# A change to a kernel

A Trainium2 kernel in raw Bass. Each change is traced through the code before it is run; then its result is given, and at the end why.

## The inputs

From the reference program:

~~~python
kernel_name = 'mk_adj_ffn_d2_adj_r2_b25ad5'
~~~

The reference program's inputs, by name, type and shape:

~~~text
x: float32 [4096, 128]
adj: float32 [4096, 4096]
L0_gnn_spatial_x: float32 [4096, 128]
L0_gnn_W_f: float32 [128, 128]
L0_gnn_b_f: float32 [128]
L0_gnn_W_s: float32 [128, 128]
L0_gnn_b_s: float32 [128]
L0_gnn_W_att: float32 [256, 1]
L0_gnn_b_att: float32 [1]
L0_ffn_U_i: float32 [128, 128]
L0_ffn_V_i: float32 [128, 128]
L0_ffn_b_i: float32 [128]
L0_ffn_U_f: float32 [128, 128]
L0_ffn_V_f: float32 [128, 128]
L0_ffn_b_f: float32 [128]
L0_ffn_U_c: float32 [128, 128]
L0_ffn_V_c: float32 [128, 128]
L0_ffn_b_c: float32 [128]
L0_ffn_U_o: float32 [128, 128]
L0_ffn_V_o: float32 [128, 128]
L0_ffn_b_o: float32 [128]
L1_gnn_Wqkv: float32 [128, 384]
L1_gnn_bqkv: float32 [384]
L1_gnn_Wout: float32 [128, 128]
L1_gnn_bout: float32 [128]
L1_gnn_graph_bias: float32 [1, 1, 1]
L1_ffn_Wg: float32 [128, 8]
L1_ffn_bg: float32 [8]
L1_ffn_bias: float32 [8]
L1_ffn_W1: float32 [8, 128, 256]
L1_ffn_b1: float32 [8, 256]
L1_ffn_W2: float32 [8, 256, 128]
L1_ffn_b2: float32 [8, 128]
~~~

## The kernel

This version passes the check below. Parts that the changes do not touch are left out, as marked.

~~~python
from contextlib import ExitStack
import numpy as np
import concourse.bass as bass
from concourse import mybir
from concourse.bass import ds
F32 = mybir.dt.float32
F16 = mybir.dt.float16
U32 = mybir.dt.uint32
ALU = mybir.AluOpType
ACT = mybir.ActivationFunctionType
AX_X = mybir.AxisListType.X
P = 128
N = 4096
TILES = N // P
GROUP = 4
GROUPS = TILES // GROUP
GW = GROUP * P
EPS = 1e-5
DEG_EPS = 1e-9
MASKED = -1e9
HEADS = 4
HD = P // HEADS
SCALE = HD ** -0.5
EXPERTS = 8
HID = 256
HT = EXPERTS * HID // P
STEPS = 16
BODY = 4 * STEPS
HALF = N // 2
UT = HALF // P
PAIR = 1024
def wait_apart(eng, signal, value):
    reg = eng.to_reg(value)
    eng.wait_ge(signal, 0)
    eng.wait_ge(signal, reg)
G_LINKS, P_LINKS, M_LINKS, E_LINKS = 24, 11, 28, 24
class Chain:
    def __init__(self, eng, sem, base=0):
        self.eng, self.sem, self.base, self.n = eng, sem, base, 0
    def __call__(self, ins, apart=False):
# ... lines 41 to 46 left out
def build(nc, d, out):
    ctx = ExitStack()
    with ctx:
        def sb(name, shape, dt=F32):
            return ctx.enter_context(nc.sbuf_tensor(name, shape, dt))
        def sem(name):
            return ctx.enter_context(nc.semaphore(name))
        x = sb("x", [P, TILES, P])
        ident = sb("ident", [P, P])
        rows = sb("rows", [P, 6, P])
        gcn_w = sb("gcn_w", [P, 2, P])
        cols = sb("cols", [P, 10])
# ... lines 59 to 64 left out
        arena = sb("arena", [P, 43008])
        psum = ctx.enter_context(nc.psum_tensor("psum", [P, 8, 512], F32))
        b_f, b_s, wa_f, wa_s, b_out, b_v = (rows[:, k, :] for k in range(6))
        b_att, g_bias = cols[:, 0:1], cols[:, 1:2]
        def view(at, shape, dt=F32):
# ... lines 70 to 78 left out
        stage = view(0, [4, N])
        feat = view(16384, [TILES, 2 * P])
        hs_t = view(20480, [N])
        xn_t = view(24576, [N + BODY])
        msg_t = view(28736, [2, GW])
        cen = view(29760, [GROUP, P])
        hs_g = view(30272, [GROUP, P])
        wrk = view(30784, [GROUP, P])
        nrm = view(31296, [GROUP, P])
        scan_v = view(31808, [3, P])
        scan_u = view(32192, [3, P])
        v_res = view(32576, [3, P])
        v_hi = view(32960, [3, P], F16)
        v_lo = view(33152, [3, P], F16)
        v_nat = view(0, [TILES, P])
        q_st = view(4096, [HEADS, N], F16)
        k_st = view(12288, [HEADS, N], F16)
        prep_t = view(28736, [GW])
        h_stage = view(29248, [GW])
        prep_qk = view(32576, [2, GW])
        prep_w = view(36864, [2 * HEADS + 1, P])
# ... lines 100 to 112 left out
        dinv = sb("dinv", [P, TILES])
        st = sb("st", [P, 4, TILES])
        small = sb("small", [P, 8, GROUP])
# ... lines 116 to 119 left out
        hc = sb("hc", [P, 1])
        cell = sb("cell", [P, 1])
        h_new = sb("h_new", [P, BODY])
        tables = sb("tables", [P, 1])
        gates_of = sb("gates", [P, 2, 2])
# ... lines 125 to 140 left out
        ht_in ht_done p_rs_in p_rs_out p_ln p_xt p_xt_out p_qk p_qk32 p_hi p_split p_v p_v_out p_chain scaled
# ... lines 142 to 150 left out
        adj_t = d["adj_t"].rearrange("(b p) n -> p b n", p=P)
# ... lines 152 to 155 left out
        def over_rows(row):
            return row.unsqueeze(1).to_broadcast([P, GROUP, P])
        def over_cols(col, n=GROUP, w=P):
            return col.unsqueeze(2).to_broadcast([P, n, w])
        def tiles_of(bank):
            return psum[:, bank, :].rearrange("p (t f) -> p t f", f=P)
        V_TILES = (4, 8, 12)
        def wait_past(eng, signal, base, more):
            if not isinstance(base, int) or base + more > 0:
                eng.wait_ge(signal, base + more)
# ... lines 166 to 172 left out
        def _(e):
# ... lines 174 to 184 left out
            for k in range(4):
                e.wait_ge(s["adj_summed"], TILES - 3 + k)
                e.dma_start(stage[:, k, :].rearrange("p (b n) -> p b n", b=8),
                            adj_t[:, 8 * k:8 * k + 8, 0:GW]).then_inc(s["adj_t_in_%d" % k], 16)
            with e.Fori(1, GROUPS) as j:
                for k in range(4):
                    e.wait_ge(s["msg_done"], j * 4 + (k - 3))
                    e.dma_start(stage[:, k, :].rearrange("p (b n) -> p b n", b=8),
                                adj_t[:, 8 * k:8 * k + 8, ds(j * GW, GW)]).then_inc(s["adj_t_in_%d" % k], 16)
            e.wait_ge(s["setup"], 2)
            e.dma_start(prep_w, d["qkv_w"]).then_inc(s["prepw_in"], 16)
            e.wait_ge(s["p_qk"], GROUPS * 2 * HEADS)
            e.wait_ge(s["p_v"], GROUPS)
# ... lines 198 to 212 left out
        def centre(v, link, src, dst, tmp, mean, var, ready):
            link(v.tensor_reduce(mean, src, AX_X, ALU.add))
            link(v.tensor_scalar(mean, mean, 1.0 / P, None, ALU.mult))
            link(v.tensor_tensor(dst, src, over_cols(mean, dst.shape[1]), ALU.subtract))
            link(v.tensor_tensor(tmp, dst, dst, ALU.mult))
            link(v.tensor_reduce(var, tmp, AX_X, ALU.add))
            v.tensor_scalar(var, var, 1.0 / P, EPS, ALU.mult, ALU.add).then_inc(ready, 1)
        def rsqrt(v, link, a, root, r, t):
            link(v.reciprocal(r, root))
            link(v.tensor_tensor(t, r, r, ALU.mult))
            link(v.tensor_tensor(t, t, a, ALU.mult))
            link(v.tensor_scalar(t, t, -0.5, 1.5, ALU.mult, ALU.add))
            link(v.tensor_tensor(r, r, t, ALU.mult))
        @block.vector
        def _(v):
# ... lines 228 to 242 left out
            v.tensor_scalar(deg[:], deg[:], DEG_EPS, None, ALU.add).then_inc(s["rs_in"], 1)
            v.wait_ge(s["rs_out"], 2)
            rsqrt(v, link, deg[:], st[:, 2, :], dinv[:], st[:, 0, :])
            v.tensor_tensor(feat, feat, over_cols(dinv[:], TILES, 2 * P), ALU.mult).then_inc(s["setup"], 1)
# ... lines 247 to 251 left out
            v.memset(hc[:], 0.0).then_inc(s["scan_hc"], 1)
            v.memset(h_hi[:], 0.0).then_inc(s["scan_hi"], 1)
            v.memset(h_lo[:], 0.0).then_inc(s["scan_lo"], 1)
            v.memset(neg_one[:], -1.0).then_inc(s["setup"], 1)
            hf = cen
            with v.Fori(0, GROUPS) as j:
                link = Chain(v, s["g_chain"], j * G_LINKS)
                xg = x[:, ds(j * GROUP, GROUP), :]
                dg = over_cols(dinv[:, ds(j * GROUP, GROUP)])
                v.wait_ge(s["msg_done"], j * 4 + 4)
                v.tensor_copy(msg_t[:, 1, :], psum[:, 1, :]).then_inc(s["msg_v"], 1)
                v.wait_ge(s["h_done"], j + 1)
                for h, bank, bias in ((hf, 2, b_f), (hs_g, 3, b_s)):
                    link(v.tensor_tensor(h, tiles_of(bank), dg, ALU.mult))
                    link(v.tensor_tensor(h, h, over_rows(bias), ALU.add))
                    link(v.tensor_scalar(h, h, 0.0, None, ALU.max))
                for k, h, w in ((0, hf, wa_f), (1, hs_g, wa_s)):
                    link(v.tensor_tensor(wrk, h, over_rows(w), ALU.mult))
                    link(v.tensor_reduce(small[:, k, :], wrk, AX_X, ALU.add))
                v.tensor_tensor(small[:, 2, :], small[:, 0, :], small[:, 1, :], ALU.add).then_inc(s["gate_in"], 1)
                link(v.tensor_tensor(hf, hf, hs_g, ALU.subtract))
                link(v.tensor_tensor(xg, xg, hs_g, ALU.add))
                v.wait_ge(s["gate_out"], j + 1)
                link(v.tensor_tensor(hf, hf, over_cols(small[:, 3, :]), ALU.mult))
                link(v.tensor_tensor(xg, xg, hf, ALU.add), True)
                centre(v, link, xg, cen, wrk, small[:, 4, :], small[:, 5, :], s["rs_in"])
                v.wait_ge(s["rs_out"], j + 3)
                rsqrt(v, link, small[:, 5, :], small[:, 6, :], small[:, 7, :], small[:, 4, :])
                v.tensor_tensor(nrm, cen, over_cols(small[:, 7, :]), ALU.mult).then_inc(s["ln_done"], 1)
                assert link.n == G_LINKS
            v.wait_ge(s["ln_done"], GROUPS)
            with v.Fori(0, N // BODY) as i:
                for k in range(BODY):
                    t1 = i * BODY + (k + 1)
                    tanh_c, gates, h_k = psum[:, 5, 0:1], gates_of[:, k % 2, :], h_new[:, k:k + 1]
                    v.wait_ge(s["scan_t"], t1)
                    v.tensor_tensor(h_hi[:], gates[:, 1:2], tanh_c, ALU.mult).then_inc(s["scan_hi"], 1)
                    v.wait_ge(s["scan_hi"], t1 + 1)
                    v.scalar_tensor_tensor(h_lo[:], tanh_c, gates[:, 1:2], h_hi[:], ALU.mult, ALU.subtract
                                           ).then_inc(s["scan_lo"], 1)
                    v.scalar_tensor_tensor(cell[:], psum[:, 4 + 2 * (k % 2), 0:1], gates[:, 0:1], hc[:],
                                           ALU.mult, ALU.add)
                    v.tensor_tensor(h_k, gates[:, 1:2], tanh_c, ALU.mult).then_inc(s["scan_h"], 1)
                    v.wait_ge(s["scan_h"], t1)
                    v.tensor_tensor(hc[:], h_k, cell[:], ALU.mult).then_inc(s["scan_hc"], 1)
                v.tensor_copy(hs_t[:, ds(i * BODY, BODY)], h_new[:]).then_inc(s["scan_kept"], 1)
            v.wait_ge(s["scan_kept"], N // BODY)
            v.tensor_scalar(cols[:, 2:6], cols[:, 2:6], SCALE, None, ALU.mult).then_inc(s["scaled"], 1)
            with v.Fori(0, GROUPS) as j:
                link = Chain(v, s["p_chain"], j * P_LINKS)
                xg = x[:, ds(j * GROUP, GROUP), :]
                v.tensor_copy(h_stage, hs_t[:, ds(j * GW, GW)]).then_inc(s["ht_in"], 1)
                v.wait_ge(s["ht_done"], j + 1)
                link(v.tensor_tensor(xg, xg, tiles_of(0), ALU.add), True)
                centre(v, link, xg, cen, wrk, small[:, 4, :], small[:, 5, :], s["p_rs_in"])
                v.wait_ge(s["p_rs_out"], j + 1)
                rsqrt(v, link, small[:, 5, :], small[:, 6, :], small[:, 7, :], small[:, 4, :])
                v.tensor_tensor(nrm, cen, over_cols(small[:, 7, :]), ALU.mult).then_inc(s["p_ln"], 1)
                v.wait_ge(s["p_v"], j + 1)
                v.tensor_tensor(v_nat[:, ds(j * GROUP, GROUP), :], tiles_of(2), over_rows(b_v), ALU.add
                                ).then_inc(s["p_v_out"], 1)
                for h in range(2 * HEADS):
                    dst = (q_st if h < HEADS else k_st)[:, h % HEADS, ds(j * GW, GW)]
                    src = prep_qk[:, h % 2, :]
                    v.wait_ge(s["p_qk32"], j * 8 + h + 1)
                    v.tensor_copy(dst, src).then_inc(s["p_hi"], 1)
                    v.wait_ge(s["p_hi"], j * 8 + h + 1)
                    if h < HEADS:
                        v.tensor_tensor(dst[64:128], src[64:128], dst[64:128], ALU.subtract
                                        ).then_inc(s["p_split"], 2)
                    else:
                        for q in (32, 96):
                            v.tensor_tensor(dst[q:q + 32], src[q:q + 32], dst[q:q + 32], ALU.subtract
                                            ).then_inc(s["p_split"], 1)
                assert link.n == P_LINKS
            def bias_quarter(t, half, q):
                u = 2 * t + half
                c = bias_a[:, half, q * 512:(q + 1) * 512]
                v.wait_ge(s["masked"], u * 4 + q + 1)
                v.scalar_tensor_tensor(c, c, g_bias, mask[:, q % 2, :], ALU.mult, ALU.add
                                       ).then_inc(s["bias_ready"], 1)
# ... lines 333 to 396 left out
            v.wait_ge(s["p_split"], GROUPS * 2 * 2 * HEADS)
# ... lines 398 to 486 left out
        def _(a):
            a.wait_ge(s["rs_in"], 1)
            a.activation(st[:, 2, :], st[:, 1, :], ACT.Sqrt).then_inc(s["rs_out"], 1)
            a.wait_ge(s["rs_in"], 2)
            a.activation(st[:, 2, :], deg[:], ACT.Sqrt).then_inc(s["rs_out"], 1)
            with a.Fori(0, GROUPS) as j:
                a.wait_ge(s["msg_done"], j * 4 + 4)
                a.activation(msg_t[:, 0, :], psum[:, 0, :], ACT.Copy).then_inc(s["msg_a"], 1)
                a.wait_ge(s["gate_in"], j + 1)
                a.activation(small[:, 3, :], small[:, 2, :], ACT.Sigmoid, bias=b_att).then_inc(s["gate_out"], 1)
                a.wait_ge(s["rs_in"], j + 3)
                a.activation(small[:, 6, :], small[:, 5, :], ACT.Sqrt).then_inc(s["rs_out"], 1)
                a.wait_ge(s["xt_done"], j + 1)
                a.activation(xn_t[:, ds(j * GW, GW)], psum[:, 4, :], ACT.Copy).then_inc(s["xt_out"], 1)
            a.wait_ge(s["setup"], 2)
            with a.Fori(0, N // BODY) as i:
                a.activation(tables[:], neg_one[:], ACT.Sigmoid)
                for k in range(BODY):
                    t1 = i * BODY + (k + 1)
                    gates = gates_of[:, k % 2, :]
                    gate_g = psum[:, 4 + 2 * (k % 2), 0:1]
# ... lines 508 to 510 left out
                    a.activation(gate_g, psum[:, 2 + bank, c:c + 1], ACT.Tanh)
                    a.wait_ge(s["scan_z"], t1)
                    a.activation(gates, psum[:, bank, c:c + STEPS + 1:STEPS], ACT.Sigmoid).then_inc(s["scan_io"], 1)
                    a.wait_ge(s["scan_io"], t1)
                    a.wait_ge(s["scan_hc"], t1)
                    a.activation(psum[:, 5, 0:1], gate_g, ACT.Tanh, bias=hc[:, 0:1], scale=gates[:, 0:1]
                                 ).then_inc(s["scan_t"], 1)
            a.wait_ge(s["scaled"], 1)
            with a.Fori(0, GROUPS) as j:
                a.wait_ge(s["p_rs_in"], j + 1)
                a.activation(small[:, 6, :], small[:, 5, :], ACT.Sqrt).then_inc(s["p_rs_out"], 1)
                a.wait_ge(s["p_xt"], j + 1)
                a.activation(prep_t, psum[:, 1, :], ACT.Copy).then_inc(s["p_xt_out"], 1)
                for h in range(2 * HEADS):
                    a.wait_ge(s["p_qk"], j * 8 + h + 1)
                    if h > 1:
                        a.wait_ge(s["p_split"], j * 4 * HEADS + 2 * (h - 1))
                    a.activation(prep_qk[:, h % 2, :], psum[:, 3 + h % 2, :], ACT.Identity,
                                 bias=cols[:, 2 + h:3 + h], scale=SCALE if h < HEADS else 1.0
                                 ).then_inc(s["p_qk32"], 1)
            def evacuate_a(u, g):
                a.wait_ge(s["tp_done"], u * UT + g + 1)
                wait_past(a, s["pv_done"], u * UT, g - 3)
                a.activation(p_t[:, g % 4, :], psum[:, 4 + g % 2, :], ACT.Copy).then_inc(s["ev_act"], 1)
# ... lines 535 to 597 left out
        def _(pe):
            pe.wait_ge(s["consts_in"], 16 * len(consts))
            pe.wait_ge(s["setup"], 1)
            with pe.Fori(0, GROUPS) as j:
                for k in range(4):
                    pe.wait_ge(s["adj_t_in_%d" % k], (j + 1) * 16)
                    for b in range(8):
                        m = 8 * k + b
                        for f in range(2):
                            mm = pe.matmul(psum[:, f, :], feat[:, m, f * P:(f + 1) * P],
                                           stage[:, k, b * GW:(b + 1) * GW], start=(m == 0), stop=(m == TILES - 1))
                    mm.then_inc(s["msg_done"], 1)
                pe.wait_ge(s["msg_a"], j + 1)
                pe.wait_ge(s["msg_v"], j + 1)
                for f in range(2):
                    for t in range(GROUP):
                        mm = pe.matmul(psum[:, 2 + f, t * P:(t + 1) * P], msg_t[:, f, t * P:(t + 1) * P],
                                       gcn_w[:, f, :], start=True, stop=True)
                mm.then_inc(s["h_done"], 1)
                pe.wait_ge(s["ln_done"], j + 1)
                for t in range(GROUP):
                    mm = pe.transpose(psum[:, 4, t * P:(t + 1) * P], nrm[:, t, :], ident[:])
                mm.then_inc(s["xt_done"], 1)
            def gate_sums(bank, g):
                return psum[:, bank, g * STEPS:(g + 1) * STEPS] if g < 2 else psum[:, 2 + bank, 0:STEPS]
            def inputs_of(bank, at, k):
                g = k // 2
                dst = gate_sums(bank, g)
                if k % 2 == 0:
                    pe.matmul(dst, scan_u[:, g, :], xn_t[:, ds(at, STEPS)], start=(g != 1), stop=False,
                              skip_group_check=True)
                else:
                    pe.matmul(dst, scan_b[:, g, :], ones[:], start=False, stop=False, skip_group_check=True)
            pe.wait_ge(s["setup"], 2)
            pe.wait_ge(s["xt_out"], GROUPS)
            for k in range(6):
                inputs_of(0, 0, k)
            with pe.Fori(0, N // BODY) as i:
# ... lines 636 to 651 left out
            pe.wait_ge(s["scan_kept"], N // BODY)
            pe.wait_ge(s["prepw_in"], 16)
            with pe.Fori(0, GROUPS) as j:
                pe.wait_ge(s["ht_in"], j + 1)
                for t in range(GROUP):
                    mm = pe.transpose(psum[:, 0, t * P:(t + 1) * P], h_stage[:, t * P:(t + 1) * P], ident[:])
                mm.then_inc(s["ht_done"], 1)
                pe.wait_ge(s["p_ln"], j + 1)
                for t in range(GROUP):
                    mm = pe.transpose(psum[:, 1, t * P:(t + 1) * P], nrm[:, t, :], ident[:])
                mm.then_inc(s["p_xt"], 1)
                pe.wait_ge(s["p_xt_out"], j + 1)
                for t in range(GROUP):
                    mm = pe.matmul(psum[:, 2, t * P:(t + 1) * P], prep_t[:, t * P:(t + 1) * P],
                                   prep_w[:, 2 * HEADS, :], start=True, stop=True)
                mm.then_inc(s["p_v"], 1)
                for h in range(2 * HEADS):
                    if h > 1:
                        pe.wait_ge(s["p_qk32"], j * 8 + (h - 1))
                    pe.matmul(psum[:, 3 + h % 2, :], prep_w[:, h, :], prep_t, start=True, stop=True
                              ).then_inc(s["p_qk"], 1)
            def scores(u, t, half, h, q):
                n = 8 * half + 2 * h + q
                wait_past(pe, s["ttr_done"], t * 16, n - 1)
                for c in range(2):
                    at = half * HALF + q * PAIR + c * 512
                    mm = pe.matmul(psum[:, 2 * q + c, :], q_st[:, h, ds(t * P, P)], k_st[:, h, at:at + 512],
                                   start=True, stop=True)
                mm.then_inc(s["qk_done"], 1)
# ... lines 681 to 708 left out
            def column(u, half, g):
                transposes(u, half, g)
                if g >= 2:
                    values(u, half, g - 2)
# ... lines 713 to 742 left out
            pe.wait_ge(s["p_split"], GROUPS * 4 * HEADS)
            pe.wait_ge(s["p_v_out"], GROUPS)
# ... lines 745 to 802 left out
def kernel(x, adj, L0_gnn_spatial_x, L0_gnn_W_f, L0_gnn_b_f, L0_gnn_W_s, L0_gnn_b_s, L0_gnn_W_att,
# ... lines 804 to 811 left out
    def per_head(w):
        return [np.tile(w[..., h * HD:(h + 1) * HD], 4) for h in range(HEADS)]
# ... lines 814 to 841 left out
    d = {k: nc.dram_tensor("in_" + k, v.shape, F32, kind="ExternalInput").ap() for k, v in arrays.items()}
    out = nc.dram_tensor("out", (N, P), F32, kind="ExternalOutput").ap()
# ... lines 844 to 846 left out
~~~

## The check

Each version is built for the chip and then run in the instruction-level simulator with its race detector on. The run must end, and the outputs must be finite and agree with the reference within bounds. A version can fail by a data race, a semaphore race, a deadlock, NaN or inf, wrong values, a read of memory that it has not written, or a refusal by the build. The simulator fills memory that was never written with NaN and refuses most reads of bytes that still belong to an earlier tile. The race detector takes semaphore waits and drains, with what follows from them, as order. Queue order serves between TensorE's matmuls and transposes, except in the row-tile case below; on another engine it does not order a compute instruction's write after an earlier compute instruction's read, whatever the distance. It also counts as data races, when nothing orders them, two engines on one PSUM bank and 32-partition quadrant, reads included; two matmuls from different row tiles of one tiling mode into one bank and quadrant; and two Pool instructions in which different Q7 cores both read or both write the same 16 partitions, the cores being counted from each operand's start partition. A wait on an engine's compute instruction covers its earlier compute instructions. Most reads of SBUF or PSUM bytes last written under another tensor's name are refused, padding included.

## Change 1, to the kernel above

~~~diff
--- before.py
+++ after.py
@@ -5,6 +5,7 @@
 from concourse.bass import ds
 F32 = mybir.dt.float32
 F16 = mybir.dt.float16
+I32 = mybir.dt.int32
 U32 = mybir.dt.uint32
 ALU = mybir.AluOpType
 ACT = mybir.ActivationFunctionType
@@ -25,7 +26,7 @@
 HID = 256
 HT = EXPERTS * HID // P
 STEPS = 16
-BODY = 4 * STEPS
+BODY = P
 HALF = N // 2
 UT = HALF // P
 PAIR = 1024
@@ -33,7 +34,21 @@
     reg = eng.to_reg(value)
     eng.wait_ge(signal, 0)
     eng.wait_ge(signal, reg)
-G_LINKS, P_LINKS, M_LINKS, E_LINKS = 24, 11, 28, 24
+G_LINKS, M_LINKS, E_LINKS = 24, 28, 24
+SG_LINKS, SP_LINKS = 27, 40
+AHEAD = GROUP
+G_BODIES = TILES - AHEAD
+class Steps:
+    def __init__(self, eng, sem, base):
+        self.eng, self.sem, self.base, self.n = eng, sem, base, 0
+    def __call__(self, op, *args, apart=False, **kw):
+        if self.n:
+            if apart:
+                wait_apart(self.eng, self.sem, self.base + self.n)
+            else:
+                self.eng.wait_ge(self.sem, self.base + self.n)
+        self.n += 1
+        return op(*args, **kw).then_inc(self.sem, 1)
 class Chain:
     def __init__(self, eng, sem, base=0):
         self.eng, self.sem, self.base, self.n = eng, sem, base, 0
@@ -77,26 +92,30 @@
                 ap = ap.rearrange("p (a b c) -> p a b c", a=shape[0], b=shape[1])
             return ap
         stage = view(0, [4, N])
-        feat = view(16384, [TILES, 2 * P])
-        hs_t = view(20480, [N])
-        xn_t = view(24576, [N + BODY])
-        msg_t = view(28736, [2, GW])
-        cen = view(29760, [GROUP, P])
-        hs_g = view(30272, [GROUP, P])
-        wrk = view(30784, [GROUP, P])
-        nrm = view(31296, [GROUP, P])
-        scan_v = view(31808, [3, P])
-        scan_u = view(32192, [3, P])
-        v_res = view(32576, [3, P])
-        v_hi = view(32960, [3, P], F16)
-        v_lo = view(33152, [3, P], F16)
+        feat = view(20480, [TILES, 2 * P])
+        msg_t = view(28672, [2, GW])
+        cen = view(29696, [GROUP, P])
+        hs_g = view(30208, [GROUP, P])
+        wrk = view(30720, [GROUP, P])
+        nrm = view(31232, [GROUP, P])
+        stage_s = view(28672, [N])
+        xn_t = view(32768, [N + STEPS])
+        prep_w = view(36880, [2 * HEADS + 1, P])
+        prep_t = view(38032, [P])
+        prep_qk = view(38160, [2, P])
+        s_msg_t = view(38416, [2, P])
+        s_h = view(38672, [2, P])
+        s_wrk = view(38928, [2, P])
+        s_cen = view(39184, [P])
+        s_nrm = view(39312, [P])
+        scan_v = view(39440, [3, P])
+        scan_u = view(39824, [3, P])
+        v_res = view(40208, [3, P])
+        v_hi = view(40592, [3, P], F16)
+        v_lo = view(40784, [3, P], F16)
         v_nat = view(0, [TILES, P])
         q_st = view(4096, [HEADS, N], F16)
         k_st = view(12288, [HEADS, N], F16)
-        prep_t = view(28736, [GW])
-        h_stage = view(29248, [GW])
-        prep_qk = view(32576, [2, GW])
-        prep_w = view(36864, [2 * HEADS + 1, P])
         score = view(20480, [2, HEADS, HALF])
         bias_a = view(36864, [2, HALF])
         p_t = view(40960, [4, GW])
@@ -120,6 +139,8 @@
         hc = sb("hc", [P, 1])
         cell = sb("cell", [P, 1])
         h_new = sb("h_new", [P, BODY])
+        h_prev = sb("h_prev", [P, BODY])
+        s_col = sb("s_col", [P, 12])
         tables = sb("tables", [P, 1])
         gates_of = sb("gates", [P, 2, 2])
         mx = sb("mx", [P, HEADS, 2])
@@ -138,7 +159,8 @@
         adj_t_in_0 adj_t_in_1 adj_t_in_2 adj_t_in_3 msg_done msg_a msg_v h_done
         gate_in gate_out rs_in rs_out ln_done xt_done xt_out g_chain s_chain s2_chain
         setup scan_z scan_zg scan_kept scan_io scan_t scan_hi scan_lo scan_h scan_hc
-        ht_in ht_done p_rs_in p_rs_out p_ln p_xt p_xt_out p_qk p_qk32 p_hi p_split p_v p_v_out p_chain scaled
+        sg_adj_in sg_msg sg_msg_t sg_w sg_gate_out sg_xt sg_xt_out side_g
+        sp_ht sp_xt sp_xt_out sp_v sp_qk sp_qk32 side_p scaled
         prepw_in bias_in_0 bias_in_1 masked bias_ready qk_done ttr_done nm_done exp_done tp_done ev_act ev_dve pv_done
         o_out y_done y0_out y_used fac_in fac_out f_chain c_chain tile_done
         m_rs_in m_rs_out m_ln m_xt m_xt_out m_lg m_ex_in m_ex_out m_comb m_ct m_ct_out m_chain
@@ -186,15 +208,15 @@
                 e.wait_ge(s["adj_summed"], TILES - 3 + k)
                 e.dma_start(stage[:, k, :].rearrange("p (b n) -> p b n", b=8),
                             adj_t[:, 8 * k:8 * k + 8, 0:GW]).then_inc(s["adj_t_in_%d" % k], 16)
-            with e.Fori(1, GROUPS) as j:
-                for k in range(4):
-                    e.wait_ge(s["msg_done"], j * 4 + (k - 3))
-                    e.dma_start(stage[:, k, :].rearrange("p (b n) -> p b n", b=8),
-                                adj_t[:, 8 * k:8 * k + 8, ds(j * GW, GW)]).then_inc(s["adj_t_in_%d" % k], 16)
-            e.wait_ge(s["setup"], 2)
             e.dma_start(prep_w, d["qkv_w"]).then_inc(s["prepw_in"], 16)
-            e.wait_ge(s["p_qk"], GROUPS * 2 * HEADS)
-            e.wait_ge(s["p_v"], GROUPS)
+            e.wait_ge(s["xt_done"], 1)
+            e.dma_start(stage_s.rearrange("p (b n) -> p b n", b=TILES), adj_t[:, :, AHEAD * P:(AHEAD + 1) * P]
+                        ).then_inc(s["sg_adj_in"], 16)
+            with e.Fori(1, G_BODIES) as i:
+                e.wait_ge(s["sg_msg"], i)
+                e.dma_start(stage_s.rearrange("p (b n) -> p b n", b=TILES), adj_t[:, :, ds((i + AHEAD) * P, P)]
+                            ).then_inc(s["sg_adj_in"], 16)
+            e.wait_ge(s["side_p"], TILES * SP_LINKS)
             for k in range(2):
                 e.dma_start(bias_a[:, k, :], adj_rows[:, 0, k * HALF:(k + 1) * HALF]).then_inc(s["bias_in_%d" % k], 16)
             with e.Fori(1, TILES) as t:
@@ -249,81 +271,151 @@
             link(v.tensor_copy(v_lo, v_res))
             link(v.memset(ones[:], 1.0))
             link(v.memset(xn_t[:, N:], 0.0))
+            v.tensor_scalar(cols[:, 2:6], cols[:, 2:6], SCALE, None, ALU.mult).then_inc(s["scaled"], 1)
             v.memset(hc[:], 0.0).then_inc(s["scan_hc"], 1)
             v.memset(h_hi[:], 0.0).then_inc(s["scan_hi"], 1)
             v.memset(h_lo[:], 0.0).then_inc(s["scan_lo"], 1)
             v.memset(neg_one[:], -1.0).then_inc(s["setup"], 1)
             hf = cen
-            with v.Fori(0, GROUPS) as j:
-                link = Chain(v, s["g_chain"], j * G_LINKS)
-                xg = x[:, ds(j * GROUP, GROUP), :]
-                dg = over_cols(dinv[:, ds(j * GROUP, GROUP)])
-                v.wait_ge(s["msg_done"], j * 4 + 4)
-                v.tensor_copy(msg_t[:, 1, :], psum[:, 1, :]).then_inc(s["msg_v"], 1)
-                v.wait_ge(s["h_done"], j + 1)
-                for h, bank, bias in ((hf, 2, b_f), (hs_g, 3, b_s)):
-                    link(v.tensor_tensor(h, tiles_of(bank), dg, ALU.mult))
-                    link(v.tensor_tensor(h, h, over_rows(bias), ALU.add))
-                    link(v.tensor_scalar(h, h, 0.0, None, ALU.max))
-                for k, h, w in ((0, hf, wa_f), (1, hs_g, wa_s)):
-                    link(v.tensor_tensor(wrk, h, over_rows(w), ALU.mult))
-                    link(v.tensor_reduce(small[:, k, :], wrk, AX_X, ALU.add))
-                v.tensor_tensor(small[:, 2, :], small[:, 0, :], small[:, 1, :], ALU.add).then_inc(s["gate_in"], 1)
-                link(v.tensor_tensor(hf, hf, hs_g, ALU.subtract))
-                link(v.tensor_tensor(xg, xg, hs_g, ALU.add))
-                v.wait_ge(s["gate_out"], j + 1)
-                link(v.tensor_tensor(hf, hf, over_cols(small[:, 3, :]), ALU.mult))
-                link(v.tensor_tensor(xg, xg, hf, ALU.add), True)
-                centre(v, link, xg, cen, wrk, small[:, 4, :], small[:, 5, :], s["rs_in"])
-                v.wait_ge(s["rs_out"], j + 3)
-                rsqrt(v, link, small[:, 5, :], small[:, 6, :], small[:, 7, :], small[:, 4, :])
-                v.tensor_tensor(nrm, cen, over_cols(small[:, 7, :]), ALU.mult).then_inc(s["ln_done"], 1)
-                assert link.n == G_LINKS
-            v.wait_ge(s["ln_done"], GROUPS)
-            with v.Fori(0, N // BODY) as i:
+            link = Chain(v, s["g_chain"])
+            xg = x[:, 0:GROUP, :]
+            dg = over_cols(dinv[:, 0:GROUP])
+            v.wait_ge(s["msg_done"], 4)
+            v.tensor_copy(msg_t[:, 1, :], psum[:, 1, :]).then_inc(s["msg_v"], 1)
+            v.wait_ge(s["h_done"], 1)
+            for h, bank, bias in ((hf, 2, b_f), (hs_g, 3, b_s)):
+                link(v.tensor_tensor(h, tiles_of(bank), dg, ALU.mult))
+                link(v.tensor_tensor(h, h, over_rows(bias), ALU.add))
+                link(v.tensor_scalar(h, h, 0.0, None, ALU.max))
+            for k, h, w in ((0, hf, wa_f), (1, hs_g, wa_s)):
+                link(v.tensor_tensor(wrk, h, over_rows(w), ALU.mult))
+                link(v.tensor_reduce(small[:, k, :], wrk, AX_X, ALU.add))
+            v.tensor_tensor(small[:, 2, :], small[:, 0, :], small[:, 1, :], ALU.add).then_inc(s["gate_in"], 1)
+            link(v.tensor_tensor(hf, hf, hs_g, ALU.subtract))
+            link(v.tensor_tensor(xg, xg, hs_g, ALU.add))
+            v.wait_ge(s["gate_out"], 1)
+            link(v.tensor_tensor(hf, hf, over_cols(small[:, 3, :]), ALU.mult))
+            link(v.tensor_tensor(xg, xg, hf, ALU.add))
+            centre(v, link, xg, cen, wrk, small[:, 4, :], small[:, 5, :], s["rs_in"])
+            v.wait_ge(s["rs_out"], 3)
+            rsqrt(v, link, small[:, 5, :], small[:, 6, :], small[:, 7, :], small[:, 4, :])
+            v.tensor_tensor(nrm, cen, over_cols(small[:, 7, :]), ALU.mult).then_inc(s["ln_done"], 1)
+            assert link.n == G_LINKS
+            def norm_step(step, k, xt, col):
+                total, mean, var, r, t = (s_col[:, col + c:col + c + 1] for c in range(5))
+                if k == 0:
+                    step(v.tensor_reduce, total, xt, AX_X, ALU.add, apart=True)
+                if k == 1:
+                    step(v.tensor_scalar, mean, total, 1.0 / P, None, ALU.mult)
+                if k == 2:
+                    step(v.tensor_scalar, s_cen, xt, mean, None, ALU.subtract)
+                if k == 3:
+                    step(v.tensor_tensor, s_wrk[:, 0, :], s_cen, s_cen, ALU.mult)
+                if k == 4:
+                    step(v.tensor_reduce, total, s_wrk[:, 0, :], AX_X, ALU.add)
+                if k == 5:
+                    step(v.tensor_scalar, var, total, 1.0 / P, EPS, ALU.mult, ALU.add)
+                if k == 6:
+                    step(v.tensor_scalar, t.bitcast(I32), var.bitcast(I32), 1, None, ALU.logical_shift_right)
+                if k == 7:
+                    step(v.tensor_scalar, r.bitcast(I32), t.bitcast(I32), -1.0, float(0x5f3759df), ALU.mult,
+                         ALU.add)
+                if 8 <= k < 17:
+                    if k % 3 == 2:
+                        step(v.scalar_tensor_tensor, t, r, r, var, ALU.mult, ALU.mult)
+                    if k % 3 == 0:
+                        step(v.tensor_scalar, t, t, -0.5, 1.5, ALU.mult, ALU.add)
+                    if k % 3 == 1:
+                        step(v.tensor_tensor, r, r, t, ALU.mult)
+                if k == 17:
+                    step(v.tensor_scalar, s_nrm, s_cen, r, None, ALU.mult)
+            def graph_v(step, i, k):
+                if k < 78:
+                    return
+                xt = x[:, ds(i + AHEAD, 1), :].rearrange("p a f -> p (a f)")
+                d_col, logit, gate = (s_col[:, c:c + 1] for c in (10, 11, 5))
+                if k == 78:
+                    step(v.tensor_copy, d_col, dinv[:, ds(i + AHEAD, 1)])
+                if k in (79, 80):
+                    f = k - 79
+                    if f == 0:
+                        v.wait_ge(s["sg_w"], i + 1)
+                    step(v.scalar_tensor_tensor, s_h[:, f, :], psum[:, 6, f * P:(f + 1) * P], d_col,
+                         rows[:, f, :], ALU.mult, ALU.add)
+                if k == 81:
+                    step(v.tensor_scalar, s_h, s_h, 0.0, None, ALU.max)
+                if k == 82:
+                    step(v.tensor_tensor, s_wrk, s_h, rows[:, 2:4, :], ALU.mult)
+                if k == 83:
+                    step(v.tensor_reduce, logit, s_wrk.rearrange("p a f -> p (a f)"), AX_X, ALU.add)
+                if k == 84:
+                    step(v.tensor_tensor, s_wrk[:, 1, :], s_h[:, 0, :], s_h[:, 1, :], ALU.subtract)
+                if k == 85:
+                    step(v.tensor_tensor, xt, xt, s_h[:, 1, :], ALU.add)
+                if k == 89:
+                    v.wait_ge(s["sg_gate_out"], i + 1)
+                    step(v.scalar_tensor_tensor, xt, s_wrk[:, 1, :], gate, xt, ALU.mult, ALU.add)
+                norm_step(step, k - 90, xt, 0)
+            def project_v(step, i, k):
+                xt = x[:, ds(i, 1), :].rearrange("p a f -> p (a f)")
+                if k == 4:
+                    v.wait_ge(s["sp_ht"], i + 1)
+                    step(v.tensor_tensor, xt, xt, psum[:, 7, 0:P], ALU.add)
+                norm_step(step, k - 5, xt, 0)
+                if k == 32:
+                    v.wait_ge(s["sp_v"], i + 1)
+                    step(v.tensor_tensor, v_nat[:, ds(i, 1), :].rearrange("p a f -> p (a f)"), psum[:, 7, 0:P],
+                         b_v, ALU.add)
+                h, part = (k - 38) // 5, (k - 38) % 5
+                if k < 38 or h >= 2 * HEADS or part > 2:
+                    return
+                dst = (q_st if h < HEADS else k_st)[:, h % HEADS, ds(i * P, P)]
+                src = prep_qk[:, h % 2, :]
+                if part == 0:
+                    v.wait_ge(s["sp_qk32"], i * 8 + (h + 1))
+                    step(v.tensor_copy, dst, src)
+                elif h < HEADS and part == 1:
+                    step(v.tensor_tensor, dst[64:128], src[64:128], dst[64:128], ALU.subtract)
+                elif h >= HEADS:
+                    q = 32 if part == 1 else 96
+                    step(v.tensor_tensor, dst[q:q + 32], src[q:q + 32], dst[q:q + 32], ALU.subtract)
+            def beside_v(i, k, steps):
+                if steps[0]:
+                    graph_v(steps[0], i, k)
+                if steps[1]:
+                    project_v(steps[1], i - 1, k)
+            def steps_of(i, graph, project):
+                return (Steps(v, s["side_g"], i * SG_LINKS) if graph else None,
+                        Steps(v, s["side_p"], (i - 1) * SP_LINKS) if project else None)
+            def scan_v_body(i, graph, project):
+                steps = steps_of(i, graph, project)
                 for k in range(BODY):
                     t1 = i * BODY + (k + 1)
-                    tanh_c, gates, h_k = psum[:, 5, 0:1], gates_of[:, k % 2, :], h_new[:, k:k + 1]
+                    tanh_c, gates, h_k = psum[:, 4, 1:2], gates_of[:, k % 2, :], h_new[:, k:k + 1]
                     v.wait_ge(s["scan_t"], t1)
                     v.tensor_tensor(h_hi[:], gates[:, 1:2], tanh_c, ALU.mult).then_inc(s["scan_hi"], 1)
                     v.wait_ge(s["scan_hi"], t1 + 1)
                     v.scalar_tensor_tensor(h_lo[:], tanh_c, gates[:, 1:2], h_hi[:], ALU.mult, ALU.subtract
                                            ).then_inc(s["scan_lo"], 1)
-                    v.scalar_tensor_tensor(cell[:], psum[:, 4 + 2 * (k % 2), 0:1], gates[:, 0:1], hc[:],
+                    v.scalar_tensor_tensor(cell[:], psum[:, 4, 0:1], gates[:, 0:1], hc[:],
                                            ALU.mult, ALU.add)
                     v.tensor_tensor(h_k, gates[:, 1:2], tanh_c, ALU.mult).then_inc(s["scan_h"], 1)
                     v.wait_ge(s["scan_h"], t1)
                     v.tensor_tensor(hc[:], h_k, cell[:], ALU.mult).then_inc(s["scan_hc"], 1)
-                v.tensor_copy(hs_t[:, ds(i * BODY, BODY)], h_new[:]).then_inc(s["scan_kept"], 1)
-            v.wait_ge(s["scan_kept"], N // BODY)
-            v.tensor_scalar(cols[:, 2:6], cols[:, 2:6], SCALE, None, ALU.mult).then_inc(s["scaled"], 1)
-            with v.Fori(0, GROUPS) as j:
-                link = Chain(v, s["p_chain"], j * P_LINKS)
-                xg = x[:, ds(j * GROUP, GROUP), :]
-                v.tensor_copy(h_stage, hs_t[:, ds(j * GW, GW)]).then_inc(s["ht_in"], 1)
-                v.wait_ge(s["ht_done"], j + 1)
-                link(v.tensor_tensor(xg, xg, tiles_of(0), ALU.add), True)
-                centre(v, link, xg, cen, wrk, small[:, 4, :], small[:, 5, :], s["p_rs_in"])
-                v.wait_ge(s["p_rs_out"], j + 1)
-                rsqrt(v, link, small[:, 5, :], small[:, 6, :], small[:, 7, :], small[:, 4, :])
-                v.tensor_tensor(nrm, cen, over_cols(small[:, 7, :]), ALU.mult).then_inc(s["p_ln"], 1)
-                v.wait_ge(s["p_v"], j + 1)
-                v.tensor_tensor(v_nat[:, ds(j * GROUP, GROUP), :], tiles_of(2), over_rows(b_v), ALU.add
-                                ).then_inc(s["p_v_out"], 1)
-                for h in range(2 * HEADS):
-                    dst = (q_st if h < HEADS else k_st)[:, h % HEADS, ds(j * GW, GW)]
-                    src = prep_qk[:, h % 2, :]
-                    v.wait_ge(s["p_qk32"], j * 8 + h + 1)
-                    v.tensor_copy(dst, src).then_inc(s["p_hi"], 1)
-                    v.wait_ge(s["p_hi"], j * 8 + h + 1)
-                    if h < HEADS:
-                        v.tensor_tensor(dst[64:128], src[64:128], dst[64:128], ALU.subtract
-                                        ).then_inc(s["p_split"], 2)
-                    else:
-                        for q in (32, 96):
-                            v.tensor_tensor(dst[q:q + 32], src[q:q + 32], dst[q:q + 32], ALU.subtract
-                                            ).then_inc(s["p_split"], 1)
-                assert link.n == P_LINKS
+                    beside_v(i, k, steps)
+                v.wait_ge(s["scan_h"], (i + 1) * BODY)
+                v.tensor_copy(h_prev[:], h_new[:]).then_inc(s["scan_kept"], 1)
+                assert not graph or steps[0].n == SG_LINKS
+                assert not project or steps[1].n == SP_LINKS
+            scan_v_body(0, True, False)
+            with v.Fori(1, G_BODIES) as i:
+                scan_v_body(i, True, True)
+            with v.Fori(G_BODIES, TILES) as i:
+                scan_v_body(i, False, True)
+            steps = steps_of(TILES, False, True)
+            for k in range(BODY):
+                beside_v(TILES, k, steps)
+            v.wait_ge(s["side_p"], TILES * SP_LINKS)
             def bias_quarter(t, half, q):
                 u = 2 * t + half
                 c = bias_a[:, half, q * 512:(q + 1) * 512]
@@ -394,7 +486,6 @@
                         bias_quarter(t + half, 1 - half, h)
                     if h and half and before:
                         combine(t - 1, 3 * (h - 1) + 2)
-            v.wait_ge(s["p_split"], GROUPS * 2 * 2 * HEADS)
             for q in range(4):
                 bias_quarter(0, 0, q)
             for half in range(2):
@@ -489,45 +580,68 @@
             a.activation(st[:, 2, :], st[:, 1, :], ACT.Sqrt).then_inc(s["rs_out"], 1)
             a.wait_ge(s["rs_in"], 2)
             a.activation(st[:, 2, :], deg[:], ACT.Sqrt).then_inc(s["rs_out"], 1)
-            with a.Fori(0, GROUPS) as j:
-                a.wait_ge(s["msg_done"], j * 4 + 4)
-                a.activation(msg_t[:, 0, :], psum[:, 0, :], ACT.Copy).then_inc(s["msg_a"], 1)
-                a.wait_ge(s["gate_in"], j + 1)
-                a.activation(small[:, 3, :], small[:, 2, :], ACT.Sigmoid, bias=b_att).then_inc(s["gate_out"], 1)
-                a.wait_ge(s["rs_in"], j + 3)
-                a.activation(small[:, 6, :], small[:, 5, :], ACT.Sqrt).then_inc(s["rs_out"], 1)
-                a.wait_ge(s["xt_done"], j + 1)
-                a.activation(xn_t[:, ds(j * GW, GW)], psum[:, 4, :], ACT.Copy).then_inc(s["xt_out"], 1)
+            a.wait_ge(s["msg_done"], 4)
+            a.activation(msg_t[:, 0, :], psum[:, 0, :], ACT.Copy).then_inc(s["msg_a"], 1)
+            a.wait_ge(s["gate_in"], 1)
+            a.activation(small[:, 3, :], small[:, 2, :], ACT.Sigmoid, bias=b_att).then_inc(s["gate_out"], 1)
+            a.wait_ge(s["rs_in"], 3)
+            a.activation(small[:, 6, :], small[:, 5, :], ACT.Sqrt).then_inc(s["rs_out"], 1)
+            a.wait_ge(s["xt_done"], 1)
+            a.activation(xn_t[:, 0:GW], psum[:, 4, :], ACT.Copy).then_inc(s["xt_out"], 1)
+            def graph_a(i, k):
+                if k == 66:
+                    a.wait_ge(s["sg_msg"], i + 1)
+                    a.activation(s_msg_t.rearrange("p a f -> p (a f)"), psum[:, 5, 0:2 * P], ACT.Copy
+                                 ).then_inc(s["sg_msg_t"], 1)
+                if k == 87:
+                    a.wait_ge(s["side_g"], i * SG_LINKS + 6)
+                    a.activation(s_col[:, 5:6], s_col[:, 11:12], ACT.Sigmoid, bias=b_att
+                                 ).then_inc(s["sg_gate_out"], 1)
+                if k == 112:
+                    a.wait_ge(s["sg_xt"], i + 1)
+                    a.activation(xn_t[:, ds((i + AHEAD) * P, P)], psum[:, 6, 2 * P:3 * P], ACT.Copy
+                                 ).then_inc(s["sg_xt_out"], 1)
+            def project_a(i, k):
+                if k == 27:
+                    a.wait_ge(s["sp_xt"], i + 1)
+                    a.activation(prep_t, psum[:, 7, 0:P], ACT.Copy).then_inc(s["sp_xt_out"], 1)
+                h = (k - 36) // 5
+                if k >= 36 and (k - 36) % 5 == 0 and h < 2 * HEADS:
+                    a.wait_ge(s["sp_qk"], i * 8 + (h + 1))
+                    a.activation(prep_qk[:, h % 2, :], psum[:, 7, 0:P], ACT.Identity,
+                                 bias=cols[:, 2 + h:3 + h], scale=SCALE if h < HEADS else 1.0
+                                 ).then_inc(s["sp_qk32"], 1)
             a.wait_ge(s["setup"], 2)
-            with a.Fori(0, N // BODY) as i:
+            a.wait_ge(s["scaled"], 1)
+            def scan_a_body(i, graph, project):
                 a.activation(tables[:], neg_one[:], ACT.Sigmoid)
                 for k in range(BODY):
                     t1 = i * BODY + (k + 1)
                     gates = gates_of[:, k % 2, :]
-                    gate_g = psum[:, 4 + 2 * (k % 2), 0:1]
+                    gate_g = psum[:, 4, 0:1]
                     bank = k // STEPS % 2
                     c = k % STEPS
                     a.wait_ge(s["scan_zg"], t1)
+                    if k or not isinstance(i, int):
+                        a.wait_ge(s["scan_h"], i * BODY + k)
                     a.activation(gate_g, psum[:, 2 + bank, c:c + 1], ACT.Tanh)
                     a.wait_ge(s["scan_z"], t1)
                     a.activation(gates, psum[:, bank, c:c + STEPS + 1:STEPS], ACT.Sigmoid).then_inc(s["scan_io"], 1)
                     a.wait_ge(s["scan_io"], t1)
                     a.wait_ge(s["scan_hc"], t1)
-                    a.activation(psum[:, 5, 0:1], gate_g, ACT.Tanh, bias=hc[:, 0:1], scale=gates[:, 0:1]
+                    a.activation(psum[:, 4, 1:2], gate_g, ACT.Tanh, bias=hc[:, 0:1], scale=gates[:, 0:1]
                                  ).then_inc(s["scan_t"], 1)
-            a.wait_ge(s["scaled"], 1)
-            with a.Fori(0, GROUPS) as j:
-                a.wait_ge(s["p_rs_in"], j + 1)
-                a.activation(small[:, 6, :], small[:, 5, :], ACT.Sqrt).then_inc(s["p_rs_out"], 1)
-                a.wait_ge(s["p_xt"], j + 1)
-                a.activation(prep_t, psum[:, 1, :], ACT.Copy).then_inc(s["p_xt_out"], 1)
-                for h in range(2 * HEADS):
-                    a.wait_ge(s["p_qk"], j * 8 + h + 1)
-                    if h > 1:
-                        a.wait_ge(s["p_split"], j * 4 * HEADS + 2 * (h - 1))
-                    a.activation(prep_qk[:, h % 2, :], psum[:, 3 + h % 2, :], ACT.Identity,
-                                 bias=cols[:, 2 + h:3 + h], scale=SCALE if h < HEADS else 1.0
-                                 ).then_inc(s["p_qk32"], 1)
+                    if graph:
+                        graph_a(i, k)
+                    if project:
+                        project_a(i - 1, k)
+            scan_a_body(0, True, False)
+            with a.Fori(1, G_BODIES) as i:
+                scan_a_body(i, True, True)
+            with a.Fori(G_BODIES, TILES) as i:
+                scan_a_body(i, False, True)
+            for k in range(BODY):
+                project_a(TILES - 1, k)
             def evacuate_a(u, g):
                 a.wait_ge(s["tp_done"], u * UT + g + 1)
                 wait_past(a, s["pv_done"], u * UT, g - 3)
@@ -598,26 +712,67 @@
         def _(pe):
             pe.wait_ge(s["consts_in"], 16 * len(consts))
             pe.wait_ge(s["setup"], 1)
-            with pe.Fori(0, GROUPS) as j:
-                for k in range(4):
-                    pe.wait_ge(s["adj_t_in_%d" % k], (j + 1) * 16)
-                    for b in range(8):
-                        m = 8 * k + b
-                        for f in range(2):
-                            mm = pe.matmul(psum[:, f, :], feat[:, m, f * P:(f + 1) * P],
-                                           stage[:, k, b * GW:(b + 1) * GW], start=(m == 0), stop=(m == TILES - 1))
-                    mm.then_inc(s["msg_done"], 1)
-                pe.wait_ge(s["msg_a"], j + 1)
-                pe.wait_ge(s["msg_v"], j + 1)
-                for f in range(2):
-                    for t in range(GROUP):
-                        mm = pe.matmul(psum[:, 2 + f, t * P:(t + 1) * P], msg_t[:, f, t * P:(t + 1) * P],
-                                       gcn_w[:, f, :], start=True, stop=True)
-                mm.then_inc(s["h_done"], 1)
-                pe.wait_ge(s["ln_done"], j + 1)
+            for k in range(4):
+                pe.wait_ge(s["adj_t_in_%d" % k], 16)
+                for b in range(8):
+                    m = 8 * k + b
+                    for f in range(2):
+                        mm = pe.matmul(psum[:, f, :], feat[:, m, f * P:(f + 1) * P],
+                                       stage[:, k, b * GW:(b + 1) * GW], start=(m == 0), stop=(m == TILES - 1))
+                mm.then_inc(s["msg_done"], 1)
+            pe.wait_ge(s["msg_a"], 1)
+            pe.wait_ge(s["msg_v"], 1)
+            for f in range(2):
                 for t in range(GROUP):
-                    mm = pe.transpose(psum[:, 4, t * P:(t + 1) * P], nrm[:, t, :], ident[:])
-                mm.then_inc(s["xt_done"], 1)
+                    mm = pe.matmul(psum[:, 2 + f, t * P:(t + 1) * P], msg_t[:, f, t * P:(t + 1) * P],
+                                   gcn_w[:, f, :], start=True, stop=True)
+            mm.then_inc(s["h_done"], 1)
+            pe.wait_ge(s["ln_done"], 1)
+            for t in range(GROUP):
+                mm = pe.transpose(psum[:, 4, t * P:(t + 1) * P], nrm[:, t, :], ident[:])
+            mm.then_inc(s["xt_done"], 1)
+            def graph_pe(i, k):
+                if k < 2 * TILES:
+                    if k == 0:
+                        pe.wait_ge(s["sg_adj_in"], (i + 1) * 16)
+                    m, f = k // 2, k % 2
+                    mm = pe.matmul(psum[:, 5, f * P:(f + 1) * P], feat[:, m, f * P:(f + 1) * P],
+                                   stage_s[:, m * P:(m + 1) * P], start=(m == 0), stop=(m == TILES - 1),
+                                   skip_group_check=True)
+                    if k == 2 * TILES - 1:
+                        mm.then_inc(s["sg_msg"], 1)
+                if k in (68, 69):
+                    f = k - 68
+                    if f == 0:
+                        pe.wait_ge(s["sg_msg_t"], i + 1)
+                    mm = pe.matmul(psum[:, 6, f * P:(f + 1) * P], s_msg_t[:, f, :], gcn_w[:, f, :],
+                                   start=True, stop=True)
+                    if f:
+                        mm.then_inc(s["sg_w"], 1)
+                if k == 110:
+                    pe.wait_ge(s["side_g"], (i + 1) * SG_LINKS)
+                    if not isinstance(i, int):
+                        pe.wait_ge(s["sg_xt_out"], i)
+                    pe.transpose(psum[:, 6, 2 * P:3 * P], s_nrm, ident[:]).then_inc(s["sg_xt"], 1)
+            def project_pe(i, k):
+                if k == 1:
+                    pe.wait_ge(s["scan_kept"], i + 1)
+                    pe.transpose(psum[:, 7, 0:P], h_prev[:], ident[:]).then_inc(s["sp_ht"], 1)
+                if k == 25:
+                    pe.wait_ge(s["side_p"], i * SP_LINKS + 19)
+                    pe.transpose(psum[:, 7, 0:P], s_nrm, ident[:]).then_inc(s["sp_xt"], 1)
+                if k == 29:
+                    pe.wait_ge(s["sp_xt_out"], i + 1)
+                    pe.matmul(psum[:, 7, 0:P], prep_t, prep_w[:, 2 * HEADS, :], start=True, stop=True
+                              ).then_inc(s["sp_v"], 1)
+                h = (k - 34) // 5
+                if k >= 34 and (k - 34) % 5 == 0 and h < 2 * HEADS:
+                    if h == 0:
+                        pe.wait_ge(s["side_p"], i * SP_LINKS + 20)
+                    else:
+                        pe.wait_ge(s["sp_qk32"], i * 8 + h)
+                    pe.matmul(psum[:, 7, 0:P], prep_w[:, h, :], prep_t, start=True, stop=True
+                              ).then_inc(s["sp_qk"], 1)
             def gate_sums(bank, g):
                 return psum[:, bank, g * STEPS:(g + 1) * STEPS] if g < 2 else psum[:, 2 + bank, 0:STEPS]
             def inputs_of(bank, at, k):
@@ -629,10 +784,11 @@
                 else:
                     pe.matmul(dst, scan_b[:, g, :], ones[:], start=False, stop=False, skip_group_check=True)
             pe.wait_ge(s["setup"], 2)
-            pe.wait_ge(s["xt_out"], GROUPS)
+            pe.wait_ge(s["xt_out"], 1)
+            pe.wait_ge(s["prepw_in"], 16)
             for k in range(6):
                 inputs_of(0, 0, k)
-            with pe.Fori(0, N // BODY) as i:
+            def scan_pe_body(i, graph, project):
                 for k in range(BODY):
                     b, c = k // STEPS % 2, k % STEPS
                     acc = [gate_sums(b, g)[:, c:c + 1] for g in range(3)]
@@ -649,27 +805,18 @@
                             mm.then_inc(s[signal], 1)
                     if c < 6:
                         inputs_of(1 - b, i * BODY + (k // STEPS + 1) * STEPS, c)
-            pe.wait_ge(s["scan_kept"], N // BODY)
-            pe.wait_ge(s["prepw_in"], 16)
-            with pe.Fori(0, GROUPS) as j:
-                pe.wait_ge(s["ht_in"], j + 1)
-                for t in range(GROUP):
-                    mm = pe.transpose(psum[:, 0, t * P:(t + 1) * P], h_stage[:, t * P:(t + 1) * P], ident[:])
-                mm.then_inc(s["ht_done"], 1)
-                pe.wait_ge(s["p_ln"], j + 1)
-                for t in range(GROUP):
-                    mm = pe.transpose(psum[:, 1, t * P:(t + 1) * P], nrm[:, t, :], ident[:])
-                mm.then_inc(s["p_xt"], 1)
-                pe.wait_ge(s["p_xt_out"], j + 1)
-                for t in range(GROUP):
-                    mm = pe.matmul(psum[:, 2, t * P:(t + 1) * P], prep_t[:, t * P:(t + 1) * P],
-                                   prep_w[:, 2 * HEADS, :], start=True, stop=True)
-                mm.then_inc(s["p_v"], 1)
-                for h in range(2 * HEADS):
-                    if h > 1:
-                        pe.wait_ge(s["p_qk32"], j * 8 + (h - 1))
-                    pe.matmul(psum[:, 3 + h % 2, :], prep_w[:, h, :], prep_t, start=True, stop=True
-                              ).then_inc(s["p_qk"], 1)
+                    if graph:
+                        graph_pe(i, k)
+                    if project:
+                        project_pe(i - 1, k)
+            scan_pe_body(0, True, False)
+            with pe.Fori(1, G_BODIES) as i:
+                scan_pe_body(i, True, True)
+            pe.wait_ge(s["sg_xt_out"], G_BODIES)
+            with pe.Fori(G_BODIES, TILES) as i:
+                scan_pe_body(i, False, True)
+            for k in range(BODY):
+                project_pe(TILES - 1, k)
             def scores(u, t, half, h, q):
                 n = 8 * half + 2 * h + q
                 wait_past(pe, s["ttr_done"], t * 16, n - 1)
@@ -740,8 +887,7 @@
                             column(w, w_half, 2)
                         if h < HEADS - 1:
                             column(w, w_half, 4 * h + 3)
-            pe.wait_ge(s["p_split"], GROUPS * 4 * HEADS)
-            pe.wait_ge(s["p_v_out"], GROUPS)
+            pe.wait_ge(s["side_p"], TILES * SP_LINKS)
             for q in range(2):
                 scores(0, 0, 0, 0, q)
             for half in range(2):
~~~

### Trace

1. Diff by hunk.
- Constants: `BODY` is 128, `AHEAD` 4, `G_BODIES` 28, `SG_LINKS` 27, `SP_LINKS` 40. `Steps` waits on its own semaphore before each op.
- Views: `feat` moves to 20480, `stage_s` is 28672..32768, `xn_t` is 32768..36880, `prep_w` is 36880..38032. Single-tile side buffers, then `scan_v` to `v_lo`, follow up to 40976.
- New tensors `h_prev` and `s_col`; new sg_*, sp_*, side_* semaphores.
- Sync: one `stage_s` load per graph body. `bias_a` now waits on `side_p`.
- Vector: group 0 is straight-line, then scan bodies carry `graph_v` (tile i+4) and `project_v` (tile i-1), and a tail runs `project_v` for tile 31.
- Scalar: `gate_g` and tanh both move to bank 4. `graph_a` and `project_a` run inside the scan, then a tail runs.
- TensorE: `graph_pe` uses banks 5 and 6, `project_pe` bank 7, then a tail. The final `p_split` and `p_v_out` waits become `side_p`.

2. Link counts. Graph has steps 78 to 85 (8), 89 (1) and norm 90 to 107 (18), which is 27. Project has k=4 (1), norm 5 to 22 (18) and k=32 (1). The q heads add 4×2 = 8 and the k heads 4×3 = 12, giving 40. Both asserts hold. Waits at +6 (logit, k=83), +19 (`s_nrm`) and +20 (`v_nat`) name the right ops.

3. Do the arena views collide? `stage_s` covers `msg_t`, `cen`, `hs_g`, `wrk` and `nrm`. Its first DMA waits `xt_done` 1, which follows `ln_done` and `h_done`, so those readers are finished. `xn_t` ends at 32768+4112 = 36880, where `prep_w` begins. `v_nat`, `q_st` and `k_st` occupy 0..20480, below `feat`, and `stage` there was consumed before `h_done`. `bias_a` overlays `prep_w`, `prep_qk` and `scan_u`, but its DMA waits `side_p` 1280, after the last Vector step, which follows `sp_qk32` and `sp_qk`, hence every TensorE scan read. The layout holds.

4. Bank 4 in the scan. Does the next `gate_g` write by Scalar meet Vector's read of bank 4? The new `a.wait_ge(s["scan_h"], i * BODY + k)` waits for the previous `h_k`. That op follows `cell`, so Vector's reads are covered. Vector reads again only after `scan_t`. Closed.

5. `h_new`: the copy into `h_prev` reads it, and the next body's k=0 rewrites column 0. Queue order on Vector does not order that. Before `h_k`, Vector waits `scan_hi >= t1 + 1`, met by this step's `h_hi`, which was issued after the copy; the wait covers it. By the same line, side ops of step k are complete before Vector's `h_lo` in step k+1, so sharing `s_col`, `s_cen` and `s_wrk` between graph (78 to 107) and project (4 to 75) is ordered.

6. Bank 5: 64 matmuls, read by Scalar at k=66, and TensorE waits `sg_msg_t` at k=68 before any rewrite. Bank 6: TensorE writes at 68/69, Vector reads at 79/80, TensorE transposes at 110 after `side_g` (i+1)*27, Scalar reads at 112. The next write at k=68 of the following body lies behind scan waits that pass through `scan_t`, hence after that Scalar read, provided the left-out scan lines still wait on Vector's scan results. Closed on that basis.

7. Bank 7, tile i: transpose of `h_prev`, Vector read (+1), TensorE waits +19, Scalar read `sp_xt_out`, value matmul, Vector read (+20), TensorE waits +20, then each head waits `sp_qk32` i*8+h. Every bank 7 reader is awaited before the next write. In the tail (i=31) these are all explicit waits, so the bank itself is safe there too.

8. Values: the integer square-root seed is rounded in fp32, since the Vector page of the Trainium skill says integers are exact only below 2^24. The seed loses low bits only, and three Newton steps (k=8 to 16) repair that. The gate algebra h_s + g(h_f - h_s) is kept. No wrong value follows.

9. Deadlock? Body order is PE1 to DVE4, DVE22 to PE25, ACT27, PE29, DVE32, PE34, ACT36, DVE38, PE39. Each wait names an earlier or equal step, so it advances. Graph runs PE63, ACT66, PE68, DVE79, ACT87, DVE89, PE110, ACT112 likewise.

10. `prep_qk`: the removed Scalar block had `if h > 1: a.wait_ge(s["p_split"], ...)`, which guarded `prep_qk[:, h % 2, :]` against Vector's reads. What replaces it? `project_a` waits only `a.wait_ge(s["sp_qk"], i * 8 + (h + 1))`. Inside the scan, head h is written at k=36+5h. Vector's last read for head h-2 is at or before k=30+5h. Before its side op, Scalar waited `scan_hc` for step k, met by Vector's `hc` of step k-1, which covers side ops through k-2 = 34+5h. The scan closes it for tiles 0 to 30.

11. Tail: `for k in range(BODY): project_a(TILES - 1, k)` contains no scan step, so no `scan_h` or `scan_hc` wait. Take i=31, h=2. Scalar waits `sp_qk` 251. TensorE's matmul for h=2 waits `sp_qk32` 31*8+2 = 250, an increment by Scalar's own h=1. The h=1 matmul waits 249, Scalar's h=0. The last Vector progress that TensorE awaited is `side_p` 31*40+20 = 1260, the `v_nat` step, before any head copy.

12. Vector for h=0 in the tail waits `sp_qk32` 249, then runs `tensor_copy(dst, src)` as link 1261 and `tensor_tensor(dst[64:128], src[64:128], ...)` as link 1262, both reading `prep_qk[:, 0, :]`. Could another wait connect 1261 or 1262 to Scalar's h=2 write? Scalar and TensorE contain none in the tail after 1260 until the final `side_p` 1280 wait on TensorE. Scalar's h=2 activation therefore writes `prep_qk[:, 0, :]` with nothing ordering it after Vector's reads. The same holds for h=3 to 7. Vector waits on Scalar, never the reverse.

13. Other tail buffers: `prep_t` is written once at k=27, after earlier TensorE reads whose results Scalar consumed. `s_nrm` is written after Vector's `sp_v` wait for tile 30, which follows every earlier transpose of it. `h_prev` is not rewritten. Only `prep_qk` is open.

14. Forecast: a write-after-read conflict between Scalar and Vector on SBUF `prep_qk` in the final tile. The missing order is present on every schedule, and every other path examined closes. The race detector should report it before values are compared.

Verdict before the run: it fails with a data race (chance of passing: 6 in 100).

### Result

The version failed with a data race.

~~~text
RaceCondition: Single-core race (core 0)
WRITE(arena) without proper synchronization with prior op READ(arena) which is DVE instruction #22618, but this WRITE is only synchronized with DVE instructions through #22617.
Prior Instruction I-4840 : DVE TensorCopy wait:S[side_p]>=1260 out=[dt.float16@arena_set+12160:[[86016, 128], [1, 128]]] in=[dt.float32@arena_set+38160:[[43008, 128], [1, 128]]]  update:S[side_p]++1
Current Instruction I-9644 : ACT Activation wait:S[sp_qk]>=251 out=[dt.float32@arena_set+38160:[[43008, 128], [1, 128]]] in=[dt.float32@psum_set+3584:[[4096, 128], [1, 128]], dt.float32@cols_set+4:[[10, 128], [1, 1]], 0.1767766952966369, 0] func=ActivationFunctionType.Identity  update:S[sp_qk32]++1
~~~

## Trying a fix

Steps 10 to 12 found this. Reader I-4840, the tail's head 0 `tensor_copy` of `prep_qk[:, 0, :]` after `side_p` 1260, races with I-9644, Scalar's head 2 activation after `sp_qk` 251. The removed `p_split` wait needs a `side_p` successor covering every read of head h-2.

~~~diff
--- before.py
+++ after.py
@@ -608,4 +608,6 @@
                 h = (k - 36) // 5
                 if k >= 36 and (k - 36) % 5 == 0 and h < 2 * HEADS:
+                    if h > 1:
+                        a.wait_ge(s["side_p"], i * SP_LINKS + (20 + 2 * (h - 1) + max(h - 5, 0)))
                     a.wait_ge(s["sp_qk"], i * 8 + (h + 1))
                     a.activation(prep_qk[:, h % 2, :], psum[:, 7, 0:P], ACT.Identity,
~~~

The waits come to 22, 24, 26, 28, 31 and 34 links into each tile, the last read of head h-2 each time. Heads 0 and 1 are already behind link 19 through `sp_xt`. Inside the scan Vector reaches those links by step 30+5h and Scalar asks at 36+5h, so no cycle arises. Later `side_p` increments follow the counted ones. The remaining risk is a second fault in the attention part, hidden until now, or wrong values. Chance of passing: 86 in 100.

The patched version passed the check.

The pass confirms the repair at `prep_qk`, though the patched version was not run on a chip. The wait cures the fault and gives up no part of the change. Inside the scan it repeats order that `scan_hc` already supplies; only the tail needs it, and no run tested the two apart. Another place to look at is bank 5, where `graph_pe` interleaves two groups, both with `start=(m == 0)`.

## Why change 1 failed

The deciding rule comes from the Trainium skill's architecture page: engines meet only through semaphores, and unsynchronised access to one memory is a real hazard. Before the change, `a.wait_ge(s["p_split"], j * 4 * HEADS + 2 * (h - 1))` held Scalar back until Vector had read the slot. The change drops that wait, and in the tail nothing takes its place, so a chip could overwrite data that Vector is still reading. How often it would was not measured.

The trace in hindsight. The forecast of the trace was right. Steps 11 and 12 decided it, and the message's pair is the write and the first read that they name.

The counts of step 2 and the distances of step 10 hold when recounted. Step 1 is loose: `if self.n:` skips the wait before the first op of each `Steps`. Step 8's "No wrong value follows" is not established. `graph_pe` interleaves two groups in bank 5, both with `start=(m == 0)`. If `start` is the `first_mm` flag of the Trainium skill's PSUM page, the second start clears the first group's written bits, and that group's next matmul overwrites its m = 0 partial sum. Step 6 looked at bank 5 for races only.

Step 6 rested on left-out scan lines, but printed code already closes bank 6: before the write at k=68 TensorE waits `sg_msg_t` for the same body, a Scalar instruction issued after the read at k=112 of the body before. The message leaves the value step (8), and what the layout step (3) says of `bias_a`, untested. The patched version keeps that code, runs to its end and agrees within the check's bounds, which does not settle the bank 5 question on a chip. Heads 3 to 7, named in step 12, were not reported separately, and the same repair line covers them.

To carry over. When a wait that guards the reuse of a double-buffered slot is removed because a surrounding loop's waits cover it, trace the drain iteration outside that loop, where those waits are absent.
